# Mamba stage: re-timing of the batch 1 preparation products inside the state loop, and the order of bank drains and C copies on the Activation queue

A Trainium2 kernel in raw Bass, reviewed for correctness before it was run.

## The reference

~~~python
import numpy as np
import jax
import jax.numpy as jnp
def _softmax(x, axis=-1):
    return jax.nn.softmax(x, axis=axis)
def _gelu(x):
    return jax.nn.gelu(x, approximate=True)
def _silu(x):
    return jax.nn.silu(x)
def _sigmoid(x):
    return jax.nn.sigmoid(x)
def _layernorm(x, axis=-1, eps=1e-05):
    m = jnp.mean(x, axis=axis, keepdims=True)
    v = jnp.var(x, axis=axis, keepdims=True)
    return (x - m) / jnp.sqrt(v + eps)
def _scatter_add(tgt, idx, src, axis=0):
    return tgt.at[idx].add(src)
def _segment_sum(src, seg, n):
    return jax.ops.segment_sum(src, seg, n)
kernel_name = 'mk_macaron_d2_jaxref_r8_dad851'
def setup_inputs(seed: int=0):
    np.random.seed(seed)
    _w = jnp.asarray
    def _L0_attn_setup():
        import jax, jax.numpy as jnp
        import numpy as np
        H = 128
        E = 256
        N = 16
        R = 64
        K = 4
        B = 2
        L = 256
        EPS = 1e-05
        def _layernorm(x, w, b):
            mu = jnp.mean(x, axis=-1, keepdims=True)
            var = jnp.mean(jnp.square(x - mu), axis=-1, keepdims=True)
            return (x - mu) * jax.lax.rsqrt(var + EPS) * w + b
        def _causal_dw_conv(x, conv_w, conv_b):
            xc = jnp.transpose(x, (0, 2, 1))
            kern = conv_w[:, None, :]
            y = jax.lax.conv_general_dilated(xc, kern, window_strides=(1,), padding=[(K - 1, 0)], feature_group_count=E, dimension_numbers=('NCH', 'OIH', 'NCH'))
            y = y + conv_b[None, :, None]
            return jnp.transpose(y, (0, 2, 1))
        def _selective_scan(x, x_proj_w, dt_proj_w, dt_proj_b, A_log, D):
            dbc = jnp.einsum('ble,ep->blp', x, x_proj_w)
            dt_r, Bm, Cm = jnp.split(dbc, [R, R + N], axis=-1)
            dt = jax.nn.softplus(jnp.einsum('blr,re->ble', dt_r, dt_proj_w) + dt_proj_b)
            A = -jnp.exp(A_log)
            def step(h, inp):
                x_t, dt_t, B_t, C_t = inp
                dA = jnp.exp(dt_t[..., None] * A)
                h = dA * h + dt_t[..., None] * B_t[:, None, :] * x_t[..., None]
                y = jnp.einsum('ben,bn->be', h, C_t)
                return (h, y)
            xs = (jnp.transpose(x, (1, 0, 2)), jnp.transpose(dt, (1, 0, 2)), jnp.transpose(Bm, (1, 0, 2)), jnp.transpose(Cm, (1, 0, 2)))
            h0 = jnp.zeros((x.shape[0], E, N), x.dtype)
            _, ys = jax.lax.scan(step, h0, xs)
            y = jnp.transpose(ys, (1, 0, 2))
            return y + x * D
        key = jax.random.key(seed)
        ks = jax.random.split(key, 8)
        s = 0.02
        return {'hidden_states': jax.random.normal(ks[0], (B, L, H), jnp.float32), 'ln_w': jnp.ones((H,), jnp.float32), 'ln_b': jnp.zeros((H,), jnp.float32), 'in_proj_w': jax.random.normal(ks[1], (H, 2 * E), jnp.float32) * s, 'in_proj_b': jnp.zeros((2 * E,), jnp.float32), 'conv_w': jax.random.normal(ks[2], (E, K), jnp.float32) * s, 'conv_b': jnp.zeros((E,), jnp.float32), 'x_proj_w': jax.random.normal(ks[3], (E, R + 2 * N), jnp.float32) * s, 'dt_proj_w': jax.random.normal(ks[4], (R, E), jnp.float32) * s, 'dt_proj_b': jax.random.uniform(ks[5], (E,), jnp.float32, -5.0, -3.0), 'A_log': jnp.log(jnp.broadcast_to(jnp.arange(1, N + 1, dtype=jnp.float32), (E, N))), 'D': jnp.ones((E,), jnp.float32), 'out_proj_w': jax.random.normal(ks[6], (E, H), jnp.float32) * s, 'out_proj_b': jnp.zeros((H,), jnp.float32)}
    _L0_attn_in = _L0_attn_setup()
    def _L0_ffn_setup():
        import jax, jax.numpy as jnp
        import numpy as np
        D_IN, D_HID = (128, 512)
        def _ternary(key, shape):
            return jax.random.randint(key, shape, -1, 2).astype(jnp.float32)
        def _tlin(x, w, s):
            return jnp.einsum('bsi,oi->bso', x, w) * s
        key = jax.random.key(seed)
        ks = jax.random.split(key, 12)
        inv = lambda fan: 1.0 / np.sqrt(fan).astype(np.float32)
        return {'x': jax.random.normal(ks[0], (4, 256, D_IN), dtype=jnp.float32), 'w1_w': _ternary(ks[1], (D_HID, D_IN)), 'w1_s': jax.random.uniform(ks[2], (D_HID,), dtype=jnp.float32) * inv(D_IN), 'w2_w': _ternary(ks[3], (D_HID, D_IN)), 'w2_s': jax.random.uniform(ks[4], (D_HID,), dtype=jnp.float32) * inv(D_IN), 'h1_w': _ternary(ks[5], (D_HID, D_HID)), 'h1_s': jax.random.uniform(ks[6], (D_HID,), dtype=jnp.float32) * inv(D_HID), 'h2_w': _ternary(ks[7], (D_HID, D_HID)), 'h2_s': jax.random.uniform(ks[8], (D_HID,), dtype=jnp.float32) * inv(D_HID), 'w3_w': _ternary(ks[9], (D_IN, D_HID)), 'w3_s': jax.random.uniform(ks[10], (D_IN,), dtype=jnp.float32) * inv(D_HID)}
    _L0_ffn_in = _L0_ffn_setup()
    def _L1_attn_setup():
        import jax, jax.numpy as jnp
        import numpy as np
        B, N, DIM = (4, 128, 128)
        HEADS, DIM_HEAD = (16, 64)
        SCALE = DIM_HEAD ** (-0.5)
        Z_THRESH = 1.5
        NEG = -1e+30
        key = jax.random.key(seed)
        k1, k2, k3 = jax.random.split(key, 3)
        inner = HEADS * DIM_HEAD
        return {'x': jax.random.normal(k1, (B, N, DIM), dtype=jnp.float32), 'w_qkv': jax.random.normal(k2, (3 * inner, DIM), dtype=jnp.float32) * 0.02, 'w_out': jax.random.normal(k3, (DIM, inner), dtype=jnp.float32) * 0.02, 'b_out': jnp.zeros((DIM,), dtype=jnp.float32)}
    _L1_attn_in = _L1_attn_setup()
    def _L1_ffn_setup():
        import jax, jax.numpy as jnp
        import numpy as np
        from jax import lax
        DIM = 128
        INTER = 64
        N_EXPERTS = 16
        TOPK = 4
        ROUTE_SCALE = 2.5
        VOCAB = 4000
        def _silu_and_mul(gu):
            gate, up = jnp.split(gu, 2, axis=-1)
            return jax.nn.silu(gate) * up
        key = jax.random.key(seed)
        ks = jax.random.split(key, 8)
        x = jax.random.normal(ks[0], (2, 64, DIM), dtype=jnp.float32)
        input_ids = jax.random.randint(ks[1], (2, 64), 0, VOCAB)
        s = 0.02
        gate_w = jax.random.normal(ks[2], (N_EXPERTS, DIM), dtype=jnp.float32) * s
        gate_b = jax.random.normal(ks[3], (N_EXPERTS,), dtype=jnp.float32) * s
        w13 = jax.random.normal(ks[4], (N_EXPERTS, 2 * INTER, DIM), dtype=jnp.float32) * s
        w2 = jax.random.normal(ks[5], (N_EXPERTS, DIM, INTER), dtype=jnp.float32) * s
        w13_s = jax.random.normal(ks[6], (2 * INTER, DIM), dtype=jnp.float32) * s
        w2_s = jax.random.normal(ks[7], (DIM, INTER), dtype=jnp.float32) * s
        return {'x': x, 'input_ids': input_ids, 'gate_w': gate_w, 'gate_b': gate_b, 'w13': w13, 'w2': w2, 'w13_s': w13_s, 'w2_s': w2_s}
    _L1_ffn_in = _L1_ffn_setup()
    _d = {'L0_attn_hidden_states': _L0_attn_in['hidden_states'], 'L0_attn_ln_w': _L0_attn_in['ln_w'], 'L0_attn_ln_b': _L0_attn_in['ln_b'], 'L0_attn_in_proj_w': _L0_attn_in['in_proj_w'], 'L0_attn_in_proj_b': _L0_attn_in['in_proj_b'], 'L0_attn_conv_w': _L0_attn_in['conv_w'], 'L0_attn_conv_b': _L0_attn_in['conv_b'], 'L0_attn_x_proj_w': _L0_attn_in['x_proj_w'], 'L0_attn_dt_proj_w': _L0_attn_in['dt_proj_w'], 'L0_attn_dt_proj_b': _L0_attn_in['dt_proj_b'], 'L0_attn_A_log': _L0_attn_in['A_log'], 'L0_attn_D': _L0_attn_in['D'], 'L0_attn_out_proj_w': _L0_attn_in['out_proj_w'], 'L0_attn_out_proj_b': _L0_attn_in['out_proj_b'], 'L0_ffn_w1_w': _L0_ffn_in['w1_w'], 'L0_ffn_w1_s': _L0_ffn_in['w1_s'], 'L0_ffn_w2_w': _L0_ffn_in['w2_w'], 'L0_ffn_w2_s': _L0_ffn_in['w2_s'], 'L0_ffn_h1_w': _L0_ffn_in['h1_w'], 'L0_ffn_h1_s': _L0_ffn_in['h1_s'], 'L0_ffn_h2_w': _L0_ffn_in['h2_w'], 'L0_ffn_h2_s': _L0_ffn_in['h2_s'], 'L0_ffn_w3_w': _L0_ffn_in['w3_w'], 'L0_ffn_w3_s': _L0_ffn_in['w3_s'], 'L1_attn_w_qkv': _L1_attn_in['w_qkv'], 'L1_attn_w_out': _L1_attn_in['w_out'], 'L1_attn_b_out': _L1_attn_in['b_out'], 'L1_ffn_input_ids': _L1_ffn_in['input_ids'], 'L1_ffn_gate_w': _L1_ffn_in['gate_w'], 'L1_ffn_gate_b': _L1_ffn_in['gate_b'], 'L1_ffn_w13': _L1_ffn_in['w13'], 'L1_ffn_w2': _L1_ffn_in['w2'], 'L1_ffn_w13_s': _L1_ffn_in['w13_s'], 'L1_ffn_w2_s': _L1_ffn_in['w2_s']}
    _x0 = _d['L0_attn_hidden_states']
    _d['L0_attn_hidden_states'] = jax.random.normal(jax.random.fold_in(jax.random.key(seed), 1), (2, 1024, 128), dtype=_x0.dtype)
    del _x0
    return _d
def reference(L0_attn_hidden_states, L0_attn_ln_w, L0_attn_ln_b, L0_attn_in_proj_w, L0_attn_in_proj_b, L0_attn_conv_w, L0_attn_conv_b, L0_attn_x_proj_w, L0_attn_dt_proj_w, L0_attn_dt_proj_b, L0_attn_A_log, L0_attn_D, L0_attn_out_proj_w, L0_attn_out_proj_b, L0_ffn_w1_w, L0_ffn_w1_s, L0_ffn_w2_w, L0_ffn_w2_s, L0_ffn_h1_w, L0_ffn_h1_s, L0_ffn_h2_w, L0_ffn_h2_s, L0_ffn_w3_w, L0_ffn_w3_s, L1_attn_w_qkv, L1_attn_w_out, L1_attn_b_out, L1_ffn_input_ids, L1_ffn_gate_w, L1_ffn_gate_b, L1_ffn_w13, L1_ffn_w2, L1_ffn_w13_s, L1_ffn_w2_s):
    def _L0_attn_ref(hidden_states, ln_w, ln_b, in_proj_w, in_proj_b, conv_w, conv_b, x_proj_w, dt_proj_w, dt_proj_b, A_log, D, out_proj_w, out_proj_b):
        import jax, jax.numpy as jnp
        import numpy as np
        H = 128
        E = 256
        N = 16
        R = 64
        K = 4
        B = 2
        L = 256
        EPS = 1e-05
        def _layernorm(x, w, b):
            mu = jnp.mean(x, axis=-1, keepdims=True)
            var = jnp.mean(jnp.square(x - mu), axis=-1, keepdims=True)
            return (x - mu) * jax.lax.rsqrt(var + EPS) * w + b
        def _causal_dw_conv(x, conv_w, conv_b):
            xc = jnp.transpose(x, (0, 2, 1))
            kern = conv_w[:, None, :]
            y = jax.lax.conv_general_dilated(xc, kern, window_strides=(1,), padding=[(K - 1, 0)], feature_group_count=E, dimension_numbers=('NCH', 'OIH', 'NCH'))
            y = y + conv_b[None, :, None]
            return jnp.transpose(y, (0, 2, 1))
        def _selective_scan(x, x_proj_w, dt_proj_w, dt_proj_b, A_log, D):
            dbc = jnp.einsum('ble,ep->blp', x, x_proj_w)
            dt_r, Bm, Cm = jnp.split(dbc, [R, R + N], axis=-1)
            dt = jax.nn.softplus(jnp.einsum('blr,re->ble', dt_r, dt_proj_w) + dt_proj_b)
            A = -jnp.exp(A_log)
            def step(h, inp):
                x_t, dt_t, B_t, C_t = inp
                dA = jnp.exp(dt_t[..., None] * A)
                h = dA * h + dt_t[..., None] * B_t[:, None, :] * x_t[..., None]
                y = jnp.einsum('ben,bn->be', h, C_t)
                return (h, y)
            xs = (jnp.transpose(x, (1, 0, 2)), jnp.transpose(dt, (1, 0, 2)), jnp.transpose(Bm, (1, 0, 2)), jnp.transpose(Cm, (1, 0, 2)))
            h0 = jnp.zeros((x.shape[0], E, N), x.dtype)
            _, ys = jax.lax.scan(step, h0, xs)
            y = jnp.transpose(ys, (1, 0, 2))
            return y + x * D
        residual = hidden_states
        hs = _layernorm(hidden_states, ln_w, ln_b)
        proj = hs @ in_proj_w + in_proj_b
        x, gate = jnp.split(proj, [E], axis=-1)
        x = _causal_dw_conv(x, conv_w, conv_b)
        x = jax.nn.silu(x)
        y = _selective_scan(x, x_proj_w, dt_proj_w, dt_proj_b, A_log, D)
        y = jax.nn.sigmoid(gate) * y
        out = y @ out_proj_w + out_proj_b + residual
        return out
    def _L0_ffn_ref(x, w1_w, w1_s, w2_w, w2_s, h1_w, h1_s, h2_w, h2_s, w3_w, w3_s):
        import jax, jax.numpy as jnp
        import numpy as np
        D_IN, D_HID = (128, 512)
        def _ternary(key, shape):
            return jax.random.randint(key, shape, -1, 2).astype(jnp.float32)
        def _tlin(x, w, s):
            return jnp.einsum('bsi,oi->bso', x, w) * s
        h = jax.nn.silu(_tlin(x, w1_w, w1_s)) * _tlin(x, w2_w, w2_s)
        h = jax.nn.gelu(_tlin(h, h1_w, h1_s), approximate=False)
        h = jax.nn.gelu(_tlin(h, h2_w, h2_s), approximate=False)
        return _tlin(h, w3_w, w3_s)
    def _L1_attn_ref(x, w_qkv, w_out, b_out):
        import jax, jax.numpy as jnp
        import numpy as np
        B, N, DIM = (4, 128, 128)
        HEADS, DIM_HEAD = (16, 64)
        SCALE = DIM_HEAD ** (-0.5)
        Z_THRESH = 1.5
        NEG = -1e+30
        b, n, _ = x.shape
        h, d = (HEADS, DIM_HEAD)
        qkv = x @ w_qkv.T
        q, k, v = jnp.split(qkv, 3, axis=-1)
        to_heads = lambda t: t.reshape(b, n, h, d).transpose(0, 2, 1, 3)
        q, k, v = (to_heads(q), to_heads(k), to_heads(v))
        dots = jnp.einsum('bhid,bhjd->bhij', q, k) * SCALE
        m = jax.nn.softmax(dots, axis=-1)
        diag = jnp.diagonal(m, axis1=-2, axis2=-1)
        mu = diag.mean(axis=-1, keepdims=True)
        sd = diag.std(axis=-1, ddof=1, keepdims=True)
        keep = jnp.abs((diag - mu) / sd) <= Z_THRESH
        valid = keep[..., :, None] & keep[..., None, :]
        masked = jnp.where(valid, dots, NEG)
        attn = jax.nn.softmax(masked, axis=-1)
        row_any = jnp.any(valid, axis=-1, keepdims=True)
        attn = jnp.where(row_any, attn, 0.0)
        out = jnp.einsum('bhij,bhjd->bhid', attn, v)
        out = out.transpose(0, 2, 1, 3).reshape(b, n, h * d)
        return out @ w_out.T + b_out
    def _L1_ffn_ref(x, input_ids, gate_w, gate_b, w13, w2, w13_s, w2_s):
        import jax, jax.numpy as jnp
        import numpy as np
        from jax import lax
        DIM = 128
        INTER = 64
        N_EXPERTS = 16
        TOPK = 4
        ROUTE_SCALE = 2.5
        VOCAB = 4000
        def _silu_and_mul(gu):
            gate, up = jnp.split(gu, 2, axis=-1)
            return jax.nn.silu(gate) * up
        B, S, D = x.shape
        xt = x.reshape(-1, D)
        T = xt.shape[0]
        scores = jax.nn.sigmoid(xt.astype(jnp.float32) @ gate_w.T)
        biased = scores + gate_b
        _, idx = lax.top_k(biased, TOPK)
        w = jnp.take_along_axis(scores, idx, axis=-1)
        w = w / jnp.sum(w, axis=-1, keepdims=True)
        w = w * ROUTE_SCALE
        comb = jnp.zeros((T, N_EXPERTS), jnp.float32)
        comb = comb.at[jnp.arange(T)[:, None], idx].add(w)
        comb = comb.astype(x.dtype)
        def expert_body(y, args):
            w13_e, w2_e, c_e = args
            h = _silu_and_mul(xt @ w13_e.T)
            return (y + c_e[:, None] * (h @ w2_e.T), None)
        y, _ = lax.scan(expert_body, jnp.zeros_like(xt), (w13, w2, comb.T))
        y = y + _silu_and_mul(xt @ w13_s.T) @ w2_s.T
        return y.astype(x.dtype).reshape(B, S, D)
    x = L0_attn_hidden_states
    x = x + 0.5 * _L0_ffn_ref(_layernorm(x, axis=-1), L0_ffn_w1_w, L0_ffn_w1_s, L0_ffn_w2_w, L0_ffn_w2_s, L0_ffn_h1_w, L0_ffn_h1_s, L0_ffn_h2_w, L0_ffn_h2_s, L0_ffn_w3_w, L0_ffn_w3_s)
    x = x + _L0_attn_ref(_layernorm(x, axis=-1), L0_attn_ln_w, L0_attn_ln_b, L0_attn_in_proj_w, L0_attn_in_proj_b, L0_attn_conv_w, L0_attn_conv_b, L0_attn_x_proj_w, L0_attn_dt_proj_w, L0_attn_dt_proj_b, L0_attn_A_log, L0_attn_D, L0_attn_out_proj_w, L0_attn_out_proj_b)
    x = x + 0.5 * _L0_ffn_ref(_layernorm(x, axis=-1), L0_ffn_w1_w, L0_ffn_w1_s, L0_ffn_w2_w, L0_ffn_w2_s, L0_ffn_h1_w, L0_ffn_h1_s, L0_ffn_h2_w, L0_ffn_h2_s, L0_ffn_w3_w, L0_ffn_w3_s)
    x = x + 0.5 * _L1_ffn_ref(_layernorm(x, axis=-1), L1_ffn_input_ids, L1_ffn_gate_w, L1_ffn_gate_b, L1_ffn_w13, L1_ffn_w2, L1_ffn_w13_s, L1_ffn_w2_s)
    x = x + _L1_attn_ref(_layernorm(x, axis=-1), L1_attn_w_qkv, L1_attn_w_out, L1_attn_b_out)
    x = x + 0.5 * _L1_ffn_ref(_layernorm(x, axis=-1), L1_ffn_input_ids, L1_ffn_gate_w, L1_ffn_gate_b, L1_ffn_w13, L1_ffn_w2, L1_ffn_w13_s, L1_ffn_w2_s)
    return x
_drawn_inputs = setup_inputs
def setup_inputs(seed=0):
    import zlib
    import numpy as np
    out = dict(_drawn_inputs(seed))
    spreads = {'L0_attn_ln_w': (1.0, 0.2),
     'L0_attn_ln_b': (0.0, 0.1),
     'L0_attn_in_proj_b': (0.0, 0.1),
     'L0_attn_conv_b': (0.0, 0.1),
     'L0_attn_D': (1.0, 0.2),
     'L0_attn_out_proj_b': (0.0, 0.1),
     'L1_attn_b_out': (0.0, 0.1)}
    factors = {}
    for name, (base, spread) in spreads.items():
        noise = np.random.default_rng([zlib.crc32(name.encode()), seed]).standard_normal(out[name].shape)
        drawn = base * np.exp(spread * noise) if base else spread * noise
        out[name] = jnp.asarray(drawn.astype(out[name].dtype))
    for name, factor in factors.items():
        out[name] = (out[name] * factor).astype(out[name].dtype)
    return out
~~~

## The kernel before

This version deadlocked:

~~~text
DeadlockException: Deadlock detected!
simulate(): machine quiescent with 10 timeline(s) still parked — deadlock:
  core 0 I-1324: parked on SemWait { wait: SyncWait { sync_type: semaphore, id: 144, ant_name: Some("mb_x_out"), wait_mode: sem_ge_imm, wait_value: Some(5), wait_reg: None }, receive_overhead_ns: 12 }
  core 0 I-2136: parked on SemWait { wait: SyncWait { sync_type: semaphore, id: 114, ant_name: Some("mb_c"), wait_mode: sem_ge_imm, wait_value: Some(6), wait_reg: None }, receive_overhead_ns: 8 }
  core 0 I-2138: parked on DeviceAcquire { device: Engine { engine: Activation, component: WAIT_STAGE }, role: OTHER, parts: DeviceParts { mask: 65535, mode: 0 } }
  core 0 I-2140: parked on DeviceAcquire { device: Engine { engine: Activation, component: WAIT_STAGE }, role: OTHER, parts: DeviceParts { mask: 65535, mode: 0 } }
  core 0 I-2142: parked on DeviceAcquire { device: Engine { engine: Activation, component: WAIT_STAGE }, role: OTHER, parts: DeviceParts { mask: 65535, mode: 0 } }
  core 0 I-2144: parked on DeviceAcquire { device: Engine { engine: Activation, component: WAIT_STAGE }, role: OTHER, parts: DeviceParts { mask: 65535, mode: 0 } }
  core 0 I-2146: parked on DeviceAcquire { device: Engine { engine: Activation, component: WAIT_STAGE }, role: OTHER, parts: DeviceParts { mask: 65535, mode: 0 } }
[cut]
~~~

Parts that the change does not touch are left out, as marked.

~~~python
from contextlib import ExitStack
import concourse.bass as bass
from concourse import mybir
F32 = mybir.dt.float32
F32R = mybir.dt.float32r
BF16 = mybir.dt.bfloat16
U32 = mybir.dt.uint32
ALU = mybir.AluOpType
ACT = mybir.ActivationFunctionType
AX = mybir.AxisListType
P = 128
BATCH = 2
SEQ = 1024
TOK = BATCH * SEQ
CH = 512
NCH = TOK // CH
EPS = 1e-5
BIG = 1e30
HID = 512
KH = HID // P
E_IN = 256
EB = E_IN // P
STATES = 16
RANK = 64
TAPS = 4
EXPERTS = 16
INTER = 64
TOPK = 4
PAIRS = EXPERTS // 2
REST = 32
ROUTE_SCALE = 2.5
TILES = TOK // P
HEADS = 16
HD = 64
GROUP = 4
SCALE = HD ** -0.5
Z_THRESH = 1.5
BLK = SEQ // P
NH = BATCH * HEADS
SLOTS = 5
COLS = [slice(ch * CH, (ch + 1) * CH) for ch in range(NCH)]
HALF = [slice(h * CH, (h + 1) * CH) for h in range(2)]
PE_EVENTS = (
# ... lines 44 to 50 left out
ACT_EVENTS = (
# ... lines 52 to 58 left out
DVE_EVENTS = (
# ... lines 60 to 67 left out
POOL_EVENTS = (
# ... lines 69 to 71 left out
DMA_EVENTS = (
# ... lines 73 to 120 left out
FFN_U = NCH * KH
FFN_V = 3 * FFN_U
FFN_TAKES = 2 * 2 * KH + 2 * 2 * KH + 2
# ... lines 124 to 145 left out
def ffn_pe(c, m_, t):
# ... lines 147 to 156 left out
    for first in range(0, NCH, 2):
# ... lines 158 to 170 left out
        for layer, name in enumerate(("h1", "h2")):
            for m in range(KH):
                for j in range(2):
# ... lines 174 to 181 left out
                    slot = m * 2 + j
                    if layer == 1 and first + 2 < NCH and slot == 0:
                        for i in range(2):
                            if t == 0:
                                pe.wait_ge(sem[f"x_load{first + 2 + i}"], 16)
                            pe.wait_ge(sem["norm_done"], 3 * (n0 + first + i) + 1)
                            norm_mean(pe, c, m_.norm_ps[i], c.x[:, COLS[first + 2 + i]])
                    if layer == 1 and first + 2 < NCH and slot == 3:
                        for i in range(2):
                            norm_variance(pe, c, n0 + first + 2 + i, m_.norm_ps[i], m_.inv[i])
# ... lines 192 to 201 left out
def ffn_act(c, m_, t):
# ... lines 203 to 213 left out
    for first in range(0, NCH, 2):
# ... lines 215 to 222 left out
        for layer, (name, s) in enumerate((("h1", c.sh1), ("h2", c.sh2))):
            for m in range(KH):
                for j in range(2):
# ... lines 226 to 230 left out
                    slot = m * 2 + j
                    if layer == 1 and first + 2 < NCH and slot == 2:
                        for i in range(2):
                            norm_square(act, c, n0 + first + 2 + i, m_.xn[i], m_.inv[i])
                    if layer == 1 and first + 2 < NCH and slot == 4:
                        load_logs(act)
                        for i in range(2):
                            norm_inverse(act, c, n0 + first + 2 + i, m_.norm_ps[i], m_.inv[i], m_.sq[i])
    act.wait_ge(sem["x_ffn"], (t + 1) * NCH)
def ffn_dve(c, m_, t):
# ... lines 241 to 259 left out
    if t == 0:
        dve.wait_ge(sem["ffn_load"], c.ffn_load_count)
        dve.eng.tensor_scalar(c.half_s3[:], c.half_s3[:], 0.5, None, ALU.mult).then_inc(sem["ffn_half"])
        for i, (k, (hi, lo)) in enumerate(c.ffn_parts.items()):
            dve.wait_ge(sem["ffn_w_hi"], i + 1)
# ... lines 265 to 267 left out
    for first in range(0, NCH, 2):
# ... lines 269 to 282 left out
        for layer in range(2):
            for m in range(KH):
                for j in range(2):
# ... lines 286 to 292 left out
                    slot = m * 2 + j
                    if layer == 1 and first + 2 < NCH and slot == 1:
                        for i in range(2):
                            if t == 0:
                                dve.wait_ge(sem[f"x_load{first + 2 + i}"], 16)
                            dve.wait_ge(sem["ffn_xn_lo"], t * NCH + first + i + 1)
                            norm_centre(dve, c, n0 + first + 2 + i, m_.norm_ps[i], c.x[:, COLS[first + 2 + i]], m_.xn[i])
                    if layer == 1 and first + 2 < NCH and slot == 5:
                        for i in range(2):
                            norm_finish(dve, c, n0 + first + 2 + i, m_.norm_ps[i], m_.xn[i], m_.inv[i], m_.sq[i])
                    if layer == 1 and first + 2 < NCH and slot == 6:
                        for i in range(2):
                            split_xn(i, first + 2 + i)
        for j in range(2):
            ch = first + j
            dve.wait_ge(sem["ffn_out"], t * NCH + ch + 1)
            dve.eng.scalar_tensor_tensor(
                c.x[:, COLS[ch]], m_.ps[ffn_bank(first, "out", 0, j)], c.half_s3[:, 0:1], c.x[:, COLS[ch]],
                ALU.mult, ALU.add).then_inc(sem["x_ffn"])
    dve.wait_ge(sem["x_ffn"], (t + 1) * NCH)
def ffn_pool(c, m_, t):
    pool, sem = c.pool, c.sem
    if t == 0:
        pool.wait_ge(sem["ffn_w_lo"], len(c.ffn_parts))
    def split_hidden(v, j, layer, m):
        hi, lo = m_.parts[layer][j]
        pool.wait_ge(sem["ffn_hi"], v + 1)
        pool.eng.tensor_tensor(lo[:, m, :], m_.hid[v % FFN_V % 4][:], hi[:, m, :].bitcast(F32),
                               ALU.subtract).then_inc(sem["ffn_lo"])
    for first in range(0, NCH, 2):
        for layer in range(3):
            for m in range(KH):
                for j in range(2):
                    split_hidden(ffn_v(t, first, layer, m, j), j, layer % 2, m)
    pool.wait_ge(sem["x_ffn"], (t + 1) * NCH)
def ffn(nc, c, t):
    with ExitStack() as mem:
        def sb(name, shape, dt=F32, where=mem):
            return where.enter_context(nc.sbuf_tensor(f"{name}_{t}", shape, dt))
        m = Core()
        xn = sb("ffn_xn", [P, 2, CH])
        m.xn = [xn[:, j, :] for j in range(2)]
        m.xn_hi = sb("ffn_xn_hi", [P, TOK], F32R)
        m.xn_lo = sb("ffn_xn_lo", [P, TOK], F32R)
        scratch = sb("ffn_scratch", [P, 4, CH])
        m.inv = [scratch[:, 2 * j, :] for j in range(2)]
        m.sq = [scratch[:, 2 * j + 1, :] for j in range(2)]
        m.silu = [sb(f"ffn_silu{i}", [P, CH]) for i in range(3)]
        m.hid = [sb(f"ffn_hid{i}", [P, CH]) for i in range(4)]
        banks = [mem.enter_context(nc.psum_tensor(f"ffn_ps{i}_{t}", [P, CH], F32))[:] for i in range(8)]
        m.norm_ps, m.ps = banks[0:2], banks[2:8]
        m.raw = {}
        with ExitStack() as early:
            if t == 0:
                for k, (hi, _) in c.ffn_parts.items():
                    m.raw[k] = sb(f"ffn_{k}_raw", hi.shape, F32, early)
                    nc.sync.dma_start(m.raw[k][:], c.dram[k]).then_inc(c.sem["ffn_load"], 16)
                    c.ffn_load_count += 16
        m.parts = [[(sb(f"ffn_hi{layer}{j}", [P, KH, CH], F32R), sb(f"ffn_lo{layer}{j}", [P, KH, CH], F32R))
                    for j in range(2)] for layer in range(2)]
        ffn_pe(c, m, t)
        ffn_act(c, m, t)
        ffn_dve(c, m, t)
        ffn_pool(c, m, t)
MB_ITEMS = BATCH * EB * STATES
MB_EPS2 = EPS * EPS / (1.0 + EPS)
MB_DECAYS, MB_STATES_HELD = 4, 4
MB_X = [("x", eb, h) for eb in (1, 0) for h in range(2)]
MB_PREP = (
    MB_X + [("conv", 0, h) for h in range(2)] + [("rank", 0, h) for h in range(2)]
    + [("dt", eb, h) for eb in range(EB) for h in range(2)] + [("gate", eb, h) for eb in range(EB) for h in range(2)],
    MB_X + [("conv", eb, h) for eb in range(EB) for h in range(2)] + [("rank", 0, h) for h in range(2)]
    + [("dt", eb, h) for eb in range(EB) for h in range(2)] + [("gate", eb, h) for eb in range(EB) for h in range(2)],
)
MB_TICKS = {
    0: (0, None), 1: (1, None), 2: (2, None), 3: (3, None), 4: (4, (0, 1)), 5: (4, (2,)), 6: (4, (3,)),
    7: (5, (0, 1)), 8: (5, (2,)), 9: (5, (3,)), 10: (6, (0, 1)), 11: (6, (2,)), 12: (6, (3,)),
    13: (7, (0, 1)), 14: (7, (2,)), 15: (7, (3,)), 18: (8, None), 19: (9, None), 20: (10, None), 21: (11, None),
    22: (12, None), 23: (13, None), 24: (14, None), 25: (15, None), 26: (16, None), 27: (17, None),
}
MB_SILU_TICK = 17
MB_SOFTPLUS_TICK = {1: (0, 1), 23: (1, 0), 29: (1, 1)}
MB_SIGMOID_TICK = {8: 0, 32: 1}
def mb_product_due(i, lag=0):
    p, taps = MB_TICKS.get(i - lag, (None, None))
    return p if taps is None or TAPS - 1 in taps else None
def mb_part(i):
    be, n = divmod(i, STATES)
    return (*divmod(be, EB), n)
def mb_emptied(b, p):
    kind, eb, h = MB_PREP[b][p]
    if kind == "x":
        return "mb_x_out", 4 * b + (1 - eb) * 2 + h + 1
    if kind == "conv":
        return ("mb_conv_out", eb * 2 + h + 1) if b else ("mb_xs", 2 * h + 1)
    if kind == "rank":
        return "mb_bc", 2 * b + h + 1
    if kind == "dt":
        return "mb_z_out", 4 * b + eb * 2 + h + 1
    return "mb_gate_out", 4 * b + eb * 2 + h + 1
def mb_bank(m, b, p):
    return m.banks[3] if b else m.banks[p % 4]
def mamba_pe(c, m):
    pe, sem = c.pe, c.sem
    def product(b, p, taps=None):
        kind, eb, h = MB_PREP[b][p]
        ps = mb_bank(m, b, p)
        before = (b, p - (1 if b else 4))
        if b and p == 0:
            before = 0, max(k for k in range(len(MB_PREP[0])) if k % 4 == 3)
        if before[1] >= 0:
            event, count = mb_emptied(*before)
            pe.wait_ge(sem[event], count)
        if kind in ("x", "gate"):
            k = eb + (EB if kind == "gate" else 0)
            pe.wait_ge(sem["mb_xn"], 2 * b + h + 1)
            pe.eng.matmul(ps, c.in_w[:, k * P:(k + 1) * P], m.xn[:, COLS[2 * b + h]],
                          start=True, stop=True).then_inc(sem[f"mb_{kind}"])
        elif kind == "conv":
            pe.wait_ge(sem["mb_start"], 2 + EB * TAPS)
            pe.wait_ge(sem["mb_x_out"], 4 * b + (1 - eb) * 2 + h + 1)
            for k in taps or range(TAPS):
                mm = pe.eng.matmul(ps, m.conv_diag[:, eb, k, :], m.conv_in[:, eb, k + h * CH:k + (h + 1) * CH],
                                   start=(k == 0), stop=(k == TAPS - 1))
                if k == TAPS - 1:
                    mm.then_inc(sem["mb_conv"])
        elif kind == "rank":
            pe.wait_ge(sem["mb_xs"], 4 * b + 2 * h + 2)
            for e in range(EB):
                mm = pe.eng.matmul(ps, c.x_w[:, e, :], m.xs[b][:, e, HALF[h]], start=(e == 0), stop=(e == EB - 1))
            mm.then_inc(sem["mb_rank"])
        else:
            pe.wait_ge(sem["mb_low"], 2 * b + h + 1)
            pe.eng.matmul(ps, c.dt_w[:, eb * P:(eb + 1) * P], m.low[:, HALF[h]],
                          start=True, stop=True).then_inc(sem["mb_z"])
    def spread_b(i):
        b, eb, n = mb_part(i)
        pe.wait_ge(sem["mb_bc"], 2 * b + 2)
        pe.wait_ge(sem["mb_pick"], 1)
        if i:
            pe.wait_ge(sem["mb_input"], i)
        else:
            pe.wait_ge(sem["mb_norm1_var"], 2)
        for h in range(2):
            mm = pe.eng.matmul(m.b_ps[:, HALF[h]], m.pick[:, n:n + 1].to_broadcast([RANK, P]), m.bc[b][:, HALF[h]],
                               start=True, stop=True)
        mm.then_inc(sem["mb_b"])
    def spread_c(i, h):
# ... lines 441 to 444 left out
        else:
            event, count = mb_emptied(0, max(k for k in range(len(MB_PREP[0])) if k % 4 == 2))
            pe.wait_ge(sem[event], count)
        pe.eng.matmul(m.c_ps, m.pick[:, STATES + n:STATES + n + 1].to_broadcast([RANK, P]), m.bc[b][:, HALF[h]],
# ... lines 449 to 461 left out
    def project_out(b, h):
        ps = m.c_ps if b and h else m.banks[3]
        pe.wait_ge(sem["mb_gated"], EB * (b + 1))
        if b == 0 and h == 0:
            event, count = mb_emptied(1, len(MB_PREP[1]) - 1)
            pe.wait_ge(sem[event], count)
        elif b and h:
            pe.wait_ge(sem["mb_c_out"], 2 * MB_ITEMS)
        else:
            pe.wait_ge(sem["x_mamba"], 2 * b + h)
# ... lines 472 to 480 left out
    pe.wait_ge(sem["mb_centred"], NCH)
    for p in range(len(MB_PREP[0])):
        product(0, p)
    spread_b(0)
    for h in range(2):
        spread_c(0, h)
    for i in range(MB_ITEMS):
        b, eb, n = mb_part(i)
        if i + 1 < MB_ITEMS:
            spread_c(i + 1, 0)
        if i in MB_TICKS:
            product(1, *MB_TICKS[i])
        if b == 1 and eb == 0 and n in (3, 4):
            project_out(0, n - 3)
        if i + 1 < MB_ITEMS:
            spread_b(i + 1)
            spread_c(i + 1, 1)
        if i >= 2:
            add_to_y(i - 2)
    add_to_y(MB_ITEMS - 2)
    add_to_y(MB_ITEMS - 1)
    for h in range(2):
        project_out(BATCH - 1, h)
    pe.wait_ge(sem["x_mamba"], NCH)
def mamba_act(c, m):
# ... lines 506 to 521 left out
    def x_out(b, p):
        _, eb, h = MB_PREP[b][p]
        act.wait_ge(sem["mb_x"], 4 * b + p + 1)
        if b:
# ... lines 526 to 529 left out
    def gate_out(b, p):
        _, eb, h = MB_PREP[b][p]
        act.wait_ge(sem["mb_gate"], 4 * b + eb * 2 + h + 1)
        if b:
# ... lines 534 to 536 left out
    def conv_out(p):
        _, eb, h = MB_PREP[1][p]
        act.wait_ge(sem["mb_conv"], 2 + eb * 2 + h + 1)
        act.eng.activation(m.xs[1][:, eb, HALF[h]], mb_bank(m, 1, p), ACT.Identity,
                           bias=c.conv_b[:, eb:eb + 1]).then_inc(sem["mb_conv_out"])
    def rank_out(b, p):
        h = MB_PREP[b][p][2]
        ps = mb_bank(m, b, p)
        act.wait_ge(sem["mb_rank"], 2 * b + h + 1)
# ... lines 546 to 548 left out
    def z_out(b, p):
        _, eb, h = MB_PREP[b][p]
        act.wait_ge(sem["mb_z"], 4 * b + eb * 2 + h + 1)
        act.eng.activation(m.dt[b][:, eb, HALF[h]], mb_bank(m, b, p), ACT.Identity,
                           bias=c.dt_b[:, eb:eb + 1]).then_inc(sem["mb_z_out"])
    def exp_of_z(b, eb):
        logs, g = sem["mb_logs"], b * EB + eb
        act.wait_ge(sem["mb_z_out"], 4 * b + 2 * eb + 2)
        if g:
            act.wait_ge(sem["mb_dt"], g)
        act.eng.activation(m.e_neg, m.dt[b][:, eb, :], ACT.Abs).then_inc(logs)
        act.wait_ge(logs, 3 * g + 1)
        act.eng.activation(m.e_neg, m.e_neg, ACT.Exp, scale=-1.0).then_inc(logs)
    def log_of_z(b, eb):
        logs, g = sem["mb_logs"], b * EB + eb
        act.wait_ge(logs, 3 * g + 2)
        act.eng.activation(m.log1p, m.e_neg, ACT.Ln, bias=1.0).then_inc(logs)
    def copy_c(i, h):
        act.wait_ge(sem["mb_c"], 2 * i + h + 1)
        if i >= 2:
            act.wait_ge(sem["mb_hc"], i - 1)
        act.eng.activation(m.c_sb[i % 2][:, HALF[h]], m.c_ps, ACT.Copy).then_inc(sem["mb_c_out"])
    def decay(i):
        b, eb, n = mb_part(i)
        act.wait_ge(sem["mb_dt"], b * EB + eb + 1)
        act.wait_ge(sem["mb_start"], 1)
        if i >= MB_DECAYS:
            act.wait_ge(sem["mb_scan"], i - MB_DECAYS + 1)
        else:
            act.wait_ge(sem["x_residual"], 2 + i // 2 * 2)
        act.eng.activation(m.d_a[i % MB_DECAYS], m.dt[b][:, eb, :], ACT.Exp,
                           scale=m.neg_a[:, eb, n:n + 1]).then_inc(sem["mb_decay"])
    load_logs(act)
    act.wait_ge(sem["mamba_load"], c.mamba_load_count)
    act.eng.activation(m.neg_a[:], c.a_log[:], ACT.Exp).then_inc(sem["mb_exp_a"])
    for ch in range(NCH):
        act.wait_ge(sem["mb_centred"], ch + 1)
        act.eng.activation(m.inv2[ch], m.hs[:, COLS[ch]], ACT.Square).then_inc(sem["mb_squared"])
    act.wait_ge(sem["mb_start"], 2)
    for ch in range(3):
        second_norm(ch)
    for p in range(4):
        x_out(0, p)
    second_norm(3)
    for h in range(2):
        act.wait_ge(sem["mb_conv"], h + 1)
        act.eng.activation(m.xs[0][:, 0, HALF[h]], mb_bank(m, 0, 4 + h), ACT.Silu, bias=c.conv_b[:, 0:1]).then_inc(sem["mb_xs"])
        act.wait_ge(sem["mb_conv_dve"], TAPS)
        act.eng.activation(m.xs[0][:, 1, HALF[h]], m.xs[0][:, 1, HALF[h]], ACT.Silu).then_inc(sem["mb_xs"])
    rank_out(0, 6)
    load_logs(act)
    first_norm(0)
    rank_out(0, 7)
    z_out(0, 8)
    first_norm(1)
    z_out(0, 9)
    exp_of_z(0, 0)
    log_of_z(0, 0)
    for ch in range(2, NCH):
        first_norm(ch)
    for i in range(2):
        decay(i)
    for h in range(2):
        z_out(0, 10 + h)
    for p in range(12, 16):
        gate_out(0, p)
    for h in range(2):
        copy_c(0, h)
    for i in range(MB_ITEMS):
        if i + 2 < MB_ITEMS:
            decay(i + 2)
        if i + 1 < MB_ITEMS:
            for h in range(2):
                copy_c(i + 1, h)
        if (p := mb_product_due(i, 1)) is not None:
            kind = MB_PREP[1][p][0]
            if kind == "x":
                x_out(1, p)
            elif kind == "conv":
                conv_out(p)
            elif kind == "rank":
                rank_out(1, p)
            elif kind == "dt":
                z_out(1, p)
            else:
                gate_out(1, p)
        if i == MB_SILU_TICK:
            for n, (h, eb) in enumerate((h, eb) for h in range(2) for eb in range(EB)):
                act.wait_ge(sem["mb_conv_out"], 4)
                act.eng.activation(m.xs[1][:, eb, HALF[h]], m.xs[1][:, eb, HALF[h]], ACT.Silu).then_inc(sem["mb_xs"])
            load_logs(act)
        if i in MB_SOFTPLUS_TICK:
            exp_of_z(*MB_SOFTPLUS_TICK[i])
        if i - 1 in MB_SOFTPLUS_TICK:
            log_of_z(*MB_SOFTPLUS_TICK[i - 1])
        if i in MB_SIGMOID_TICK:
            b = MB_SIGMOID_TICK[i]
            act.wait_ge(sem["mb_gate_out"], 4 * b + 4)
            act.eng.activation(m.gate[b][:], m.gate[b][:], ACT.Sigmoid).then_inc(sem["mb_sigmoid"])
            load_logs(act)
    act.wait_ge(sem["x_mamba"], NCH)
def mamba_dve(c, m):
    dve, sem = c.dve, c.sem
    def second_norm(ch):
        done = sem["mb_norm2"]
        dve.wait_ge(sem["mb_norm2_logs"], 3 * ch + 3)
        dve.eng.scalar_tensor_tensor(m.sq2[ch], m.banks[4 + ch], MB_EPS2, m.sq2[ch], ALU.add, ALU.mult).then_inc(done)
        dve.wait_ge(done, 3 * ch + 1)
        dve.eng.scalar_tensor_tensor(m.sq2[ch], m.sq2[ch], 3.0, m.inv2[ch], ALU.subtract, ALU.mult).then_inc(done)
        dve.wait_ge(done, 3 * ch + 2)
        dve.eng.scalar_tensor_tensor(m.xn[:, COLS[ch]], m.hs[:, COLS[ch]], -0.5, m.sq2[ch], ALU.mult, ALU.mult).then_inc(done)
        dve.wait_ge(done, 3 * ch + 3)
        dve.eng.tensor_scalar(m.xn[:, COLS[ch]], m.xn[:, COLS[ch]], c.ln_w[:, 0:1], c.ln_b[:, 0:1],
                              ALU.mult, ALU.add).then_inc(sem["mb_xn"])
    def first_norm_var(ch):
        dve.wait_ge(sem["mb_norm1_logs"], 2 * ch + 2)
        dve.eng.scalar_tensor_tensor(m.sq1[ch], m.banks[4 + ch], c.eps[:, 0:1], m.sq1[ch],
                                     ALU.add, ALU.mult).then_inc(sem["mb_norm1_var"])
    def first_norm(ch):
        done = sem["mb_norm1"]
        dve.wait_ge(sem["mb_norm1_var"], ch + 1)
        dve.eng.scalar_tensor_tensor(m.sq1[ch], m.sq1[ch], 3.0, m.inv1[ch], ALU.subtract, ALU.mult).then_inc(done)
        dve.wait_ge(done, 2 * ch + 1)
        dve.eng.scalar_tensor_tensor(m.sq1[ch], m.hs[:, COLS[ch]], -0.5, m.sq1[ch], ALU.mult, ALU.mult).then_inc(done)
        dve.wait_ge(done, 2 * ch + 2)
        dve.eng.scalar_tensor_tensor(c.x[:, COLS[ch]], m.sq1[ch], c.out_b[:, 0:1], c.x[:, COLS[ch]],
                                     ALU.add, ALU.add).then_inc(sem["x_residual"])
    def rest_of_bc(b, p):
        h = MB_PREP[b][p][2]
        dve.wait_ge(sem["mb_low"], 2 * b + h + 1)
        dve.eng.tensor_tensor(m.bc[b][32:RANK, HALF[h]], mb_bank(m, b, p)[RANK + 32:P, :],
                              m.bc[b][32:RANK, HALF[h]].bitcast(F32), ALU.subtract).then_inc(sem["mb_bc"])
    def drain(b, eb):
        dve.wait_ge(sem["mb_y"], STATES * (EB * b + eb + 1))
        dve.eng.scalar_tensor_tensor(m.y_ps[:], m.xs[b][:, eb, :], c.d_skip[:, eb:eb + 1], m.y_ps[:],
                                     ALU.mult, ALU.add).then_inc(sem["mb_skip"])
        dve.wait_ge(sem["mb_skip"], EB * b + eb + 1)
        dve.wait_ge(sem["mb_sigmoid"], b + 1)
        dve.eng.tensor_tensor(m.dtx[b][:, eb, :], m.y_ps[:], m.gate[b][:, eb, :], ALU.mult).then_inc(sem["mb_gated"])
    def add_out(b, h):
        ch = 2 * b + h
        dve.wait_ge(sem["mb_out"], ch + 1)
        dve.eng.tensor_tensor(c.x[:, COLS[ch]], c.x[:, COLS[ch]], m.c_ps if b and h else m.banks[3],
                              ALU.add).then_inc(sem["x_mamba"])
    dve.wait_ge(sem["mamba_load"], c.mamba_load_count)
    dve.wait_ge(sem["mb_exp_a"], 1)
    dve.eng.tensor_scalar(m.neg_a[:], m.neg_a[:], -1.0, None, ALU.mult).then_inc(sem["mb_start"])
    dve.eng.memset(m.eps2[:], EPS * EPS).then_inc(sem["mb_start"])
    for ch in range(NCH):
        dve.wait_ge(sem["mb_mean"], ch + 1)
        dve.eng.tensor_tensor(m.hs[:, COLS[ch]], c.x[:, COLS[ch]], m.banks[ch], ALU.subtract).then_inc(sem["mb_centred"])
    dve.eng.memset(m.conv_in[:, :, 0:TAPS - 1], 0.0).then_inc(sem["mb_pad"])
    for eb in range(EB):
        for k in range(TAPS):
            dve.eng.tensor_scalar(m.conv_diag[:, eb, k, :], c.ident[:], c.conv_w[:, eb, k:k + 1], None,
                                  ALU.mult).then_inc(sem["mb_start"])
    dve.eng.tensor_copy(m.pick[:], c.pick_raw[:]).then_inc(sem["mb_pick"])
    for ch in range(2):
        second_norm(ch)
    conv = sem["mb_conv_dve"]
    dve.wait_ge(sem["mb_x_out"], 2)
    dve.wait_ge(sem["mb_pad"], 1)
    dve.eng.tensor_scalar(m.xs[0][:, 1, :], m.conv_in[:, 1, 0:SEQ], c.conv_w[:, 1, 0:1], c.conv_b[:, 1:2],
                          ALU.mult, ALU.add).then_inc(conv)
    for k in range(1, TAPS):
        dve.wait_ge(conv, k)
        dve.eng.scalar_tensor_tensor(m.xs[0][:, 1, :], m.conv_in[:, 1, k:k + SEQ], c.conv_w[:, 1, k:k + 1],
                                     m.xs[0][:, 1, :], ALU.mult, ALU.add).then_inc(conv)
    for ch in range(2, NCH):
        second_norm(ch)
    rest_of_bc(0, 6)
    first_norm_var(0)
    first_norm(0)
    rest_of_bc(0, 7)
    first_norm_var(1)
    first_norm(1)
    dt, log1p = m.dt[0][:, 0, :], sem["mb_log1p"]
    dve.wait_ge(sem["mb_logs"], 2)
    dve.eng.tensor_scalar(m.soft, m.e_neg, 1.0, -1.0, ALU.add, ALU.add).then_inc(log1p)
    dve.wait_ge(log1p, 1)
    dve.eng.tensor_tensor(m.soft, m.e_neg, m.soft, ALU.subtract).then_inc(log1p)
    dve.wait_ge(log1p, 2)
    dve.eng.scalar_tensor_tensor(dt, dt, 0.0, m.soft, ALU.max, ALU.add).then_inc(log1p)
    dve.wait_ge(log1p, 3)
    dve.wait_ge(sem["mb_logs"], 3)
    dve.eng.tensor_tensor(dt, dt, m.log1p, ALU.add).then_inc(sem["mb_dt"])
    dve.wait_ge(sem["mb_dt"], 1)
    dve.eng.tensor_tensor(m.dtx[0][:, 0, :], dt, m.xs[0][:, 0, :], ALU.mult).then_inc(sem["mb_first_dtx"])
    dve.wait_ge(sem["mb_first_dtx"], 1)
    for ch in range(2, NCH):
        first_norm_var(ch)
    dve.wait_ge(sem["mb_norm1_var"], NCH)
    dve.wait_ge(sem["mb_norm2"], 3 * NCH)
    for i in range(MB_ITEMS):
        b, eb, n = mb_part(i)
        if i >= STATES:
            dve.wait_ge(sem["mb_dtx"], b * EB + eb)
        dve.wait_ge(sem["mb_b"], i + 1)
        if i:
            dve.wait_ge(sem["mb_scan"], i)
        dve.eng.tensor_tensor(m.u_ps[:], m.dtx[b][:, eb, :], m.b_ps[:], ALU.mult).then_inc(sem["mb_input"])
        if (p := mb_product_due(i, 2)) is not None and MB_PREP[1][p][0] == "rank":
            rest_of_bc(1, p)
        if i - 5 in MB_SOFTPLUS_TICK:
            b1, eb1 = MB_SOFTPLUS_TICK[i - 5]
            dt = m.dt[b1][:, eb1, :]
            dve.wait_ge(sem["mb_soft"], 3 * (b1 * EB + eb1))
            dve.eng.scalar_tensor_tensor(dt, dt, 0.0, m.log1p, ALU.max, ALU.add).then_inc(sem["mb_dt"])
        if n == 2 and i > STATES:
            drain(*mb_part(i - 3)[0:2])
        if b == 1 and eb == 0 and n in (4, 5):
            add_out(0, n - 4)
        dve.wait_ge(sem["mb_decay"], i + 1)
        dve.wait_ge(sem["mb_input"], i + 1)
        if i >= MB_STATES_HELD:
            dve.wait_ge(sem["mb_y"], i - MB_STATES_HELD + 1)
        dve.eng.tensor_tensor_scan(m.state[i % MB_STATES_HELD], m.d_a[i % MB_DECAYS], m.u_ps[:], 0.0,
                                   ALU.mult, ALU.add).then_inc(sem["mb_scan"])
        if i == 0:
            for ch in range(2, NCH):
                first_norm(ch)
    drain(BATCH - 1, EB - 1)
    for h in range(2):
        add_out(BATCH - 1, h)
    dve.wait_ge(sem["x_mamba"], NCH)
def mamba_pool(c, m):
    pool, sem = c.pool, c.sem
    soft = sem["mb_soft"]
    for i in range(MB_ITEMS):
        if i - 6 in MB_SOFTPLUS_TICK:
            b, eb = MB_SOFTPLUS_TICK[i - 6]
            pool.wait_ge(sem["mb_dt"], b * EB + eb + 1)
            if b:
                pool.wait_ge(sem["mb_xs"], 8)
            pool.eng.tensor_tensor(m.dtx[b][:, eb, :], m.dt[b][:, eb, :], m.xs[b][:, eb, :],
                                   ALU.mult).then_inc(sem["mb_dtx"])
        pool.wait_ge(sem["mb_scan"], i + 1)
        pool.wait_ge(sem["mb_c_out"], 2 * i + 2)
        pool.eng.tensor_tensor(m.state[i % MB_STATES_HELD], m.state[i % MB_STATES_HELD], m.c_sb[i % 2],
                               ALU.mult).then_inc(sem["mb_hc"])
        if i - 1 in MB_SOFTPLUS_TICK:
            b, eb = MB_SOFTPLUS_TICK[i - 1]
            g = b * EB + eb
            pool.wait_ge(sem["mb_logs"], 3 * g + 2)
            pool.wait_ge(sem["mb_dt"], g)
            pool.eng.tensor_scalar(m.soft, m.e_neg, 1.0, -1.0, ALU.add, ALU.add).then_inc(soft)
        if i - 2 in MB_SOFTPLUS_TICK:
            b, eb = MB_SOFTPLUS_TICK[i - 2]
            g = b * EB + eb
            pool.wait_ge(soft, 3 * g - 2)
            pool.eng.tensor_tensor(m.soft, m.e_neg, m.soft, ALU.subtract).then_inc(soft)
        if i - 4 in MB_SOFTPLUS_TICK:
            b, eb = MB_SOFTPLUS_TICK[i - 4]
            g = b * EB + eb
            pool.wait_ge(sem["mb_logs"], 3 * g + 3)
            pool.wait_ge(soft, 3 * g - 1)
            pool.eng.tensor_tensor(m.log1p, m.log1p, m.soft, ALU.add).then_inc(soft)
    pool.wait_ge(sem["x_mamba"], NCH)
def mamba(nc, c):
    with ExitStack() as mem:
        def sb(name, shape, dt=F32):
            return mem.enter_context(nc.sbuf_tensor(name, shape, dt))
        def per_batch(name, shape, dt=F32):
            return [sb(f"{name}{b}", shape, dt) for b in range(BATCH)]
        m = Core()
        m.pick = c.pick
        m.xn = sb("mb_xn", [P, TOK])
# ... lines 816 to 833 left out
        tiles = [mem.enter_context(nc.psum_tensor(f"mb_{k}_ps", [P, 2 * CH], F32)) for k in ("y", "c", "b", "u")]
# ... lines 835 to 841 left out
MOE_G = NCH * (PAIRS + 1)
MOE_W = ("gate_in", "up_in", "experts_w2", "shared_in", "shared_w2")
MOE_LOADS = {
# ... lines 845 to 880 left out
def moe_pe(c, m, t):
# ... lines 882 to 918 left out
    def expert_out(g):
# ... lines 920 to 922 left out
        hi, lo = m.hid[g % 5]
        if p == 0 and ch >= 2:
            pe.wait_ge(sem["x_moe"], t * NCH + ch - 2 + 1)
        pe.wait_ge(sem["moe_lo"], t * MOE_G + g + 1)
# ... lines 927 to 975 left out
def moe_dve(c, m, t):
# ... lines 977 to 1031 left out
    for g in range(MOE_G):
# ... lines 1033 to 1052 left out
        dve.eng.tensor_copy(m.hid[g % 5][0][rows, :], prod).then_inc(sem["moe_hi"])
        if p == 1 and ch:
            add_out(ch - 1)
    add_out(NCH - 1)
# ... lines 1057 to 1071 left out
def moe(nc, c, t):
    with ExitStack() as mem:
        def sb(name, shape, dt=F32):
            return mem.enter_context(nc.sbuf_tensor(f"{name}_{t}", shape, dt))
# ... lines 1076 to 1106 left out
        m.banks = [mem.enter_context(nc.psum_tensor(f"moe_ps{i}_{t}", [P, CH], F32))[:] for i in range(8)]
# ... lines 1108 to 1113 left out
AT_FIRST, AT_LAST = -BLK * 2, BLK * (NH - 1) + BLK * 5
STATS = 7
SHIFT_ROW, MASK_ROW = 0, 32
CROSS, MAIN = 0, 1
PARTS = 7
AT_SPLIT, AT_QK, AT_SCORES, AT_STATS, AT_MEAN, AT_SQUARE, AT_MASK, AT_BEST, AT_SHIFT = -10, -7, 0, 8, 9, 10, 11, 12, 20
AT_TURNED, AT_PV, AT_PV_OUT, AT_RECIP, AT_SPREAD, AT_NORM, AT_OUT = 22, 23, 31, 33, 34, 36, 38
def due(t, offset, n=1):
    h, k = divmod(t - offset, BLK)
    return (h, k) if 0 <= h < NH and k < n else None
def group_due(t):
    for g in range(NH // GROUP):
        for part in range(2):
            if t == AT_PV + g * GROUP * BLK + part * (BLK // 2) - 3:
                return g, part
    return None
def pair_due(t):
    at = due(t, AT_OUT)
    return at[0] if at and at[0] % 2 == 1 else None
def attention_slots():
    order = []
    for t in range(AT_FIRST, AT_LAST):
# ... lines 1136 to 1151 left out
        if at := group_due(t):
            order.append(("values", *at))
        if (h := pair_due(t)) is not None:
            order.append(("out", h, 0))
    return order, {key: n for n, key in enumerate(order)}
# ... lines 1157 to 1313 left out
def attention_pe(c, m):
# ... lines 1315 to 1393 left out
    def weigh(h, blk):
# ... lines 1395 to 1399 left out
        pe.wait_ge(sem["at_v_lo"], 2 * g + 1 + blk // (BLK // 2))
        if blk == 0 and h:
            pe.wait_ge(sem["at_pv_out"], h)
        for hf in range(2):
# ... lines 1404 to 1422 left out
    for t in range(AT_FIRST, AT_LAST):
# ... lines 1424 to 1439 left out
        if at := group_due(t):
            values(*at)
        if (h := pair_due(t)) is not None:
            project_out(h)
        if at := due(t, AT_PV, BLK):
# ... lines 1445 to 1500 left out
def attention_dve(c, m):
# ... lines 1502 to 1539 left out
    def negate_mean(h):
        a = of(h)
        dve.wait_ge(sem["at_mean"], h + 1)
        dve.eng.tensor_scalar(a["neg_mean"][:], slot("mean", h)[:, 0:1], -1.0 / SEQ, None, ALU.mult).then_inc(stats)
    def keeps(h):
        r, a = STATS * h, of(h)
        dve.wait_ge(sem["at_square"], h + 1)
        dve.eng.tensor_scalar(a["limit"][:], slot("square", h)[:, 0:1], Z_THRESH ** 2 / (SEQ - 1), None,
                              ALU.mult).then_inc(stats)
        dve.eng.tensor_scalar(a["varies"][:], slot("square", h)[:, 0:1], 0.0, None, ALU.is_gt).then_inc(stats)
        dve.wait_ge(sem["at_dev"], h + 1)
        dve.wait_ge(stats, r + 5)
# ... lines 1552 to 1568 left out
    for t in range(AT_FIRST, AT_LAST):
# ... lines 1570 to 1573 left out
        if at := due(t, AT_RECIP):
            dve.wait_ge(sem["den_move"], 16 * (at[0] + 1))
            dve.eng.tensor_scalar(m.den[:], m.den[:], 1.0 / BIG, None, ALU.max).then_inc(sem["at_recip"])
            dve.wait_ge(sem["at_recip"], 2 * at[0] + 1)
            dve.eng.reciprocal(m.recip[:], m.den[:]).then_inc(sem["at_recip"])
        if (h := pair_due(t - 1)) is not None:
            pair, b = h % HEADS // 2, h // HEADS
            cols = slice(b * SEQ, (b + 1) * SEQ)
# ... lines 1582 to 1609 left out
def attention_pool(c, m):
# ... lines 1611 to 1613 left out
    for t in range(AT_FIRST, AT_LAST):
        if (at := due(t, AT_SPLIT)) and at[0] >= 2:
            pool.wait_ge(sem["at_norm"], norms_before(t))
            pool.wait_ge(sem["at_qk"], at[0] - 2 + 1)
            split_head_weights(c, m, at[0])
        if (at := due(t, AT_SPLIT)) and 1 <= at[0] < SLOTS:
            fill_spare_rows(c, m, at[0])
        if at := due(t, AT_TURNED, BLK):
# ... lines 1622 to 1641 left out
def attention(nc, c):
    with ExitStack() as mem:
        def sb(name, shape, dt=F32, where=mem):
            return where.enter_context(nc.sbuf_tensor(name, shape, dt))
# ... lines 1646 to 1657 left out
        with ExitStack() as early:
# ... lines 1659 to 1663 left out
            m.banks = [early.enter_context(nc.psum_tensor(f"at_nps{i}", [P, CH], F32))[:] for i in range(8)]
# ... lines 1665 to 1690 left out
        m.recip_row = nc.dram_tensor("at_recip_row", (1, SEQ), F32).ap()
        m.pv_ps = mem.enter_context(nc.psum_tensor("at_pv_ps", [P, 2 * CH], F32))
        m.ps = [mem.enter_context(nc.psum_tensor(f"at_ps{i}", [P, 2 * CH], F32)) for i in range(3)]
# ... lines 1694 to 1699 left out
def build(nc, a, out):
    c = Core()
    with ExitStack() as mem:
        def sb(name, shape, dt=F32, where=mem):
            return where.enter_context(nc.sbuf_tensor(name, shape, dt))
        c.sem = {name: mem.enter_context(nc.semaphore(name))
# ... lines 1706 to 1779 left out
def laid_out(v):
# ... lines 1781 to 1785 left out
    T = lambda w: np.ascontiguousarray(w.T)
# ... lines 1787 to 1791 left out
    pick = np.tile(np.eye(2 * STATES, dtype=np.float32), (2, 1))
# ... lines 1793 to 1796 left out
    return {
# ... lines 1798 to 1818 left out
        "gate_b": np.ascontiguousarray(np.broadcast_to(np.tile(v[M + "gate_b"], TOK // P), (P, TOK // P * EXPERTS))),
# ... lines 1820 to 1824 left out
def kernel(**inputs):
# ... lines 1826 to 1830 left out
    aps = {k: nc.dram_tensor(f"in_{k}", w.shape, mybir.dt.from_np(w.dtype), kind="ExternalInput").ap()
           for k, w in arrays.items()}
    out = nc.dram_tensor("out", (P, TOK), F32, kind="ExternalOutput").ap()
# ... lines 1834 to 1837 left out
~~~

## The change

The mamba stage prepares batch 1 (input projection, convolution, rank, dt and gate products) one product at a time inside the 64-item state loop, through the single spare bank `m.banks[3]`. The change lets the Activation engine empty that bank before it copies the next C rows, so that the tensor engine can go on to the second half of C. The rank products are spaced two items apart and the Vector engine takes their remainder one item after the product. The later products and the two batch 1 softplus chains move back to match.

~~~diff
--- before.py
+++ after.py
@@ -366,13 +366,13 @@
 )
 MB_TICKS = {
     0: (0, None), 1: (1, None), 2: (2, None), 3: (3, None), 4: (4, (0, 1)), 5: (4, (2,)), 6: (4, (3,)),
     7: (5, (0, 1)), 8: (5, (2,)), 9: (5, (3,)), 10: (6, (0, 1)), 11: (6, (2,)), 12: (6, (3,)),
-    13: (7, (0, 1)), 14: (7, (2,)), 15: (7, (3,)), 18: (8, None), 19: (9, None), 20: (10, None), 21: (11, None),
-    22: (12, None), 23: (13, None), 24: (14, None), 25: (15, None), 26: (16, None), 27: (17, None),
+    13: (7, (0, 1)), 14: (7, (2,)), 15: (7, (3,)), 18: (8, None), 20: (9, None), 22: (10, None), 23: (11, None),
+    24: (12, None), 25: (13, None), 26: (14, None), 27: (15, None), 28: (16, None), 29: (17, None),
 }
 MB_SILU_TICK = 17
-MB_SOFTPLUS_TICK = {1: (0, 1), 23: (1, 0), 29: (1, 1)}
+MB_SOFTPLUS_TICK = {1: (0, 1), 25: (1, 0), 31: (1, 1)}
 MB_SIGMOID_TICK = {8: 0, 32: 1}
 def mb_product_due(i, lag=0):
     p, taps = MB_TICKS.get(i - lag, (None, None))
     return p if taps is None or TAPS - 1 in taps else None
@@ -616,11 +616,8 @@
         copy_c(0, h)
     for i in range(MB_ITEMS):
         if i + 2 < MB_ITEMS:
             decay(i + 2)
-        if i + 1 < MB_ITEMS:
-            for h in range(2):
-                copy_c(i + 1, h)
         if (p := mb_product_due(i, 1)) is not None:
             kind = MB_PREP[1][p][0]
             if kind == "x":
                 x_out(1, p)
@@ -631,8 +628,11 @@
             elif kind == "dt":
                 z_out(1, p)
             else:
                 gate_out(1, p)
+        if i + 1 < MB_ITEMS:
+            for h in range(2):
+                copy_c(i + 1, h)
         if i == MB_SILU_TICK:
             for n, (h, eb) in enumerate((h, eb) for h in range(2) for eb in range(EB)):
                 act.wait_ge(sem["mb_conv_out"], 4)
                 act.eng.activation(m.xs[1][:, eb, HALF[h]], m.xs[1][:, eb, HALF[h]], ACT.Silu).then_inc(sem["mb_xs"])
@@ -746,9 +746,9 @@
         dve.wait_ge(sem["mb_b"], i + 1)
         if i:
             dve.wait_ge(sem["mb_scan"], i)
         dve.eng.tensor_tensor(m.u_ps[:], m.dtx[b][:, eb, :], m.b_ps[:], ALU.mult).then_inc(sem["mb_input"])
-        if (p := mb_product_due(i, 2)) is not None and MB_PREP[1][p][0] == "rank":
+        if (p := mb_product_due(i, 1)) is not None and MB_PREP[1][p][0] == "rank":
             rest_of_bc(1, p)
         if i - 5 in MB_SOFTPLUS_TICK:
             b1, eb1 = MB_SOFTPLUS_TICK[i - 5]
             dt = m.dt[b1][:, eb1, :]
~~~

## The check

The check is the build for the chip, then a run in the instruction-level simulator with its race detector on. The run must end, and the outputs must be finite and agree with the reference within bounds. The ways it can end:

A. it passes
B. a data race: two accesses to the same memory (SBUF, PSUM or DRAM) that nothing orders, a PSUM bank conflict among them
C. a semaphore race: a wait that different increments can meet, or an increment or clear that is not ordered with a wait and can change what the wait sees
D. deadlock or hang: instructions wait on each other for ever, whether the build finds the cycle, the simulator stops, or the run times out
E. NaN or inf turns up in an output or on the way
F. wrong values: finite, but they differ from the reference by more than the check allows
G. a read of memory that was never written or still holds another tile's data, or an access out of bounds
H. the build refuses the kernel: no space, an operand or instruction that the hardware rules do not allow, or a check of the builder such as low-precision accumulation
I. the chip stops the program with an error

## The review, before the run

**Old cycle.** At item 1 the PE issued `spread_c(2, 0)`, then waited in `product(1, 1)` for `mb_x_out >= 5`. ACT at item 1 stood in `copy_c(2, 1)` on `mb_c >= 6`, with `x_out(1, 0)` behind it. ACT now runs `decay(i + 2)`, then the drain of tick i-1, then `copy_c(i + 1, h)`. A drain's product was issued at PE item i-1 before `spread_c(i, 1)`, which ACT has already consumed. PE item i can therefore pass.

**Ticks 0–3 (x).** `before` asks `mb_x_out` 5, 6, 7 for p = 1, 2, 3, and 8 for the first conv. ACT supplies them at items 1, 2, 3, 4, before the copies. `decay(2)` and `decay(3)` need `x_residual` 4, which DVE gives at item 0 after scan 0. Safe.

**Ticks 4–15 (conv).** Only the call holding tap 3 is due, so drains fall at ACT items 7, 10, 13, 16. PE items 7, 10, 13 wait for `mb_conv_out` 1, 2, 3. The fourth arrives at item 16, before `MB_SILU_TICK = 17`. Silu takes `mb_xs` from 4 to 8; rank needs 6 and 8.

**Rank.** This is the tightest place.
- p = 8 is issued at PE item 18, `rank_out` runs at ACT item 19, and `rest_of_bc` at DVE item 19 waits for `mb_low` 3.
- DVE item 19 needs `mb_b` 20 from `spread_b(19)` at PE item 18, so it does not depend on PE item 20.
- PE item 20 waits for `mb_bc` 3 before overwriting bank 3. That count also implies ACT's read is over.
- p = 9 repeats this at items 20 and 21; p = 10 at item 22 waits for `mb_bc` 4. With adjacent ranks and lag 2 this would have locked.

**dt and gate.** p = 10–13 sit on ticks 22–25 and drain at ACT 23–26; p = 14–17 sit on 26–29 and drain at 27–30. Each consecutive wait is met by ACT in the same item, before its C copies. `project_out(0, 0)` at item 35 wants `mb_gate_out` 8, reached at item 30. The sigmoid at item 32 wants the same count.

**Softplus (1, 0), g = 2.**
- `exp_of_z` at 25 wants `mb_z_out` 6, reached at 24.
- Pool runs at 26, 27 and 29 and reaches `mb_soft` 6. DVE at item 30 sets `mb_dt` 3.
- `decay(32)` at ACT item 30 waits for that same count. DVE item 30 needs only `mb_b` 31 from PE item 29 and Pool item 29, which needs scan 29 and `mb_c_out` 60 from ACT item 28. There is no cycle, though no slack either.
- Pool's `dtx` comes at the head of item 31, before its scan wait, so DVE item 32 gets `mb_dtx` 2.

**Softplus (1, 1), g = 3.** exp is at 31, Ln at 32 before the sigmoid, Pool at 32, 33, 35, DVE at 36 with `mb_soft` 9. `add_out(0, 0)` follows in that DVE item, and PE item 36 waits for it. Pool item 35 does not depend on PE item 36. `mb_dt` 3 guards `e_neg` and `log1p` reuse.

**Rings.** `d_a` (4) is guarded by `mb_scan`, `state` (4) by `mb_y`, `c_sb` (2) by `mb_hc`, `b_ps` by `mb_input`, `u_ps` by `mb_scan`. None changes.

**PSUM.** C uses `m.c_ps` while the products use `m.banks[3]`; the Trainium skill's "PSUM — Partial Sum Buffer" page makes the bank × 32-partition quadrant the unit of conflict and of `first_mm` clearing. Split conv taps are not interleaved with another group in bank 3. DVE operations shown take at most one PSUM tensor input.

**Semaphores.** Each count touched is incremented by one engine in program order. Same-engine reuse, such as Abs after `z_out` or Silu in place, has a wait.

**Numerics and reads.** Arithmetic is unchanged. `conv_in` padding remains zero and batch 1 fills the rest. `drain(1, ...)` reads `xs[1]` after `mb_dtx`, which follows `mb_xs` 8.

**Least trust.** The prior run stopped near item 1, so the remainder of the mamba loop and the later stages were not reached in that run. The hidden wait in `gate_out` for b = 1 and the storage of `gate[1]`, `e_neg`, `soft` and `log1p` cannot be checked here. Later gates make an early-overwrite race less likely.

Chances: A 0.66, B 0.08, C 0.02, D 0.09, E 0.02, F 0.08, G 0.02, H 0.02, I 0.01.

Forecast: A

## The result

The version passed the check.

## Why

**The cycle of the earlier run.** On the PE, item 1 issues `spread_c(2, 0)`, then `product(1, 1)`, then `spread_c(2, 1)`. The product waits for the drain of p = 0, which `mb_emptied` gives as `mb_x_out` 4 + 0 + 0 + 1 = 5. On ACT, the old item 1 ran `copy_c(2, 0)` and `copy_c(2, 1)`, then `x_out(1, 0)`. The second copy waits for `mb_c` 2·2 + 1 + 1 = 6. The PE therefore waited for an `x_out` behind that copy, while the copy waited for a spread behind the product. The two waits in the dump, `mb_x_out` 5 and `mb_c` 6, match these counts.

**Why the new order ends it.** ACT item i now drains the product of PE item i-1 before `copy_c(i + 1, h)`. That product was issued before `spread_c(i, 1)`, whose output ACT copied one item earlier. By the printed lines the drain needs nothing from PE item i, and every consecutive tick (x, dt, gate) uses this. The conv ticks use it too: PE item 7 needs `mb_conv_out` 1 from ACT item 7.

**Rank.** Bank 3 is read by `rank_out` and then by `rest_of_bc`, which waits for `mb_low`. The next product waits for `mb_bc`, the count of that last reader. The first rank is issued at PE item 18 and finished at DVE item 19. That item needs `mb_b` 20 from `spread_b(19)`, issued at PE item 18, so PE item 20 gets `mb_bc` 3.

With ranks at 18 and 19 and the old lag of 2, `rest_of_bc` would fall at DVE item 20, behind `mb_b` 21. That spread follows the blocked product in PE item 19, so the engines would lock (not run). By the same count, either the spacing or the shorter lag alone removes this cycle (not run).

**Softplus.** The dt drains of block 0 now fall at ACT items 23 and 24. `exp_of_z(1, 0)` at item 25 finds `mb_z_out` 6. Left at tick 23, ACT would have waited for its own drain at item 24 (not run). At the other end, `decay(32)` at ACT item 30 waits for `mb_dt` 3 from DVE item 30. That item needs `spread_b(30)` from PE item 29, and Pool item 29, which needs `mb_c_out` 60 from ACT item 28. Neither lies behind `decay(32)`.

**Later users of bank 3.** The last gate drain is at ACT item 30. `project_out(0, 0)` at PE item 35 waits for `mb_gate_out` 8.

**Values.** The visible change alters no operand or formula. It moves instructions between existing guards, such as `mb_hc` for `c_sb` and `mb_scan` for `d_a`.

**Not settled.** The two runs do not separate the reorder, the spacing, the lag and the softplus ticks. Parts of `x_out`, `gate_out` and `rank_out`, the wait in `spread_c` for i > 0 and the bank layout are among the lines left out. For those, the pass with the race detector on is the evidence.

## On a chip

The pass covers one instruction timing with its race detector on. The chip's own timing, and its activation results where the simulator may differ, stay open; the Trainium skill's "ScalarE: Activation LUTs" page measures `exp` off by up to 165 ULP for inputs in [1, 2). Nothing shown is a chip run.

## The review in hindsight

The forecast was right. The deciding step was the general rule: "A drain's product was issued at PE item i-1 before `spread_c(i, 1)`, which ACT has already consumed." It covers all consecutive ticks at once, and the review then treated rank separately because there the DVE, and not ACT, frees the bank.

One remark is too strict: "There is no cycle, though no slack either" about `decay(32)`. With the softplus one item later, DVE item 31 would supply `mb_dt` 3. It would need `spread_b(31)`, which PE item 30 issues before `spread_c(31, 1)`, and Pool item 30, which needs `mb_c_out` 62 from ACT item 29. Neither lies behind `decay(32)`, so by the printed lines one item of slack remains (not run). Two items later, the last Pool step would fall at Pool item 31, which needs `mb_c_out` 64 from a copy at ACT item 30, behind `decay(32)`, and the cycle would close (not run).

## What to carry to other kernels

When two in-order engines pass several buffers back and forth in one loop, write both engines' waits in code order for one trip, and check that each wait is met by something not behind the other engine's current wait. Draining the older product before taking the newer one broke such a cycle here. After a deadlock is fixed, count the rest of the loop afresh, because the failing run never reached it: a buffer freed by a third engine has its own lag, and a shifted tick moves every wait that depends on it.
